# A change to a kernel

A Trainium2 kernel in Tile. Each change is traced through the code before it is run; then its result is given, and at the end why.

## The inputs

From the reference program:

~~~python
kernel_name = 'mk_gnn_resnorm_d4_gnn_r8_2c6a7d'
~~~

The reference program's inputs, by name, type and shape:

~~~text
x: float32 [12500, 32]
src: int32 [400000]
dst: int32 [400000]
edge_attr_2: float32 [400000, 2]
edge_attr_3: float32 [400000, 3]
edge_attr_5: float32 [400000, 5]
edge_weight: float32 [400000]
edge_weight1: float32 [400000, 1]
L0_gnn_W: float32 [6, 8, 8]
L1_gnn_weight: float32 [4, 4, 32, 32]
L2_gnn_g: float32 [32, 96]
L2_gnn_mu: float32 [3, 2]
L2_gnn_sigma: float32 [3, 2]
L2_gnn_root: float32 [32, 32]
L2_gnn_bias: float32 [32]
L3_gnn_w1: float32 [1, 64]
L3_gnn_b1: float32 [64]
L3_gnn_w2: float32 [64, 384]
L3_gnn_b2: float32 [384]
~~~

## The kernel

This version passes the check below. Parts that the changes do not touch are left out, as marked.

~~~python
import math
from contextlib import ExitStack, nullcontext
import concourse.bass as bass
import concourse.tile as tile
from concourse import mybir
from concourse.bass import ds
from concourse.masks import make_identity
from concourse._compat import with_exitstack
F32 = mybir.dt.float32
I32 = mybir.dt.int32
AF = mybir.ActivationFunctionType
ALU = mybir.AluOpType
AX = mybir.AxisListType
DVE = mybir.EngineType.DVE
SP = mybir.EngineType.SP
PSUM = bass.MemoryType.PSUM
DRAM = bass.MemoryType.DRAM
P = 128
F = 32
T = 5
G = 25
W = 64
B = 5
Q = 4
BN = 16
S3 = 3
LAG = 2
V = 16
EPS_LN = 1e-5
COMBOS = [(0, 0, 0), (0, 1, 1), (1, 0, 1), (1, 1, 0), (1, 1, 1), (2, 1, 1)]
def split(n):
    p = max(d for d in range(1, P + 1) if n % d == 0)
    return p, n // p
@with_exitstack
def kernel_body(
    ctx: ExitStack,
    tc: tile.TileContext,
    x_in: bass.AP,
    src_t: bass.AP,
    dst_t: bass.AP,
    src_n: bass.AP,
    dst_n: bass.AP,
    sh_t: bass.AP,
    ea2_t: bass.AP,
    ew_n: bass.AP,
    w0: bass.AP,
    w1: bass.AP,
    l2_g: bass.AP,
    l2_mu: bass.AP,
    l2_sigma: bass.AP,
    l2_root: bass.AP,
    l2_bias: bass.AP,
    l3_w1: bass.AP,
    l3_b1: bass.AP,
    l3_w2: bass.AP,
    l3_b2: bass.AP,
    cg_rows: bass.AP,
    cg_coef: bass.AP,
    out: bass.AP,
):
    nc = tc.nc
    N = x_in.shape[0]
    NG = src_t.shape[0]
    GT = G * T
    NS = NG * G
    SE = T * P
    PB, NB = split(N)
    PQ, RQ = split(NS)
    const = ctx.enter_context(tc.tile_pool(name="const", bufs=1))
    dram = ctx.enter_context(tc.tile_pool(name="dram", bufs=1, space=DRAM))
    ident = const.tile([P, P], F32, name="ident")
    make_identity(nc, ident)
    iota_s = const.tile([P, W], F32, name="iota_s")
    nc.gpsimd.iota(
        iota_s, pattern=[[1, W]], base=0, channel_multiplier=0, allow_small_or_imprecise_dtypes=True
    )
    psc = ctx.enter_context(tc.tile_pool(name="psc", bufs=1, space=PSUM))
    consts = psc.tile([P, W + P], F32, name="consts")
    iota_w, before_p = consts[:, 0:W], consts[:, W : W + P]
    nc.vector.tensor_copy(iota_w, iota_s)
    past = const.tile([P, 1], F32, name="past")
    nc.gpsimd.iota(
        past, pattern=[[0, 1]], base=N, channel_multiplier=1, allow_small_or_imprecise_dtypes=True
    )
    before = const.tile([P, P], F32, name="before")
# ... lines 86 to 96 left out
    eps_ln = const.tile([P, 1], F32, name="eps_ln")
    nc.vector.memset(eps_ln, EPS_LN)
    nodes = ctx.enter_context(tc.tile_pool(name="nodes", bufs=1))
    x_cur = nodes.tile([PB, NB, F], F32, name="x_cur")
    src_c = nodes.tile([P, GT], I32, name="src_c")
    rel_c = nodes.tile([P, G, T], F32, name="rel_c")
    base_c = nodes.tile([1, G], I32, name="base_c")
    def from_rows(queue, out, in_):
        p = PB // 16 * 16
        queue.dma_start(out[:p], in_[:p])
        if p < PB:
            queue.dma_start(out[p:], in_[p:])
    layer0 = ctx.enter_context(ExitStack())
    acc0 = layer0.enter_context(tc.tile_pool(name="acc0", bufs=1)).tile([124, 2, N + W], F32, name="acc0")
    nc.vector.memset(acc0, 0.0)
    xgs0 = layer0.enter_context(tc.tile_pool(name="xgs0", bufs=3))
    base_i = const.tile([1, NS], I32, name="base_i")
    src_all = const.tile([P, NG, GT], I32, name="src_all")
    rel_all = const.tile([P, NG, GT], F32, name="rel_all")
    wins_i = const.tile([1, NG], I32, name="wins_i")
    wide_i = const.tile([1, 1], I32, name="wide_i")
    nc.sync.dma_start(src_all, src_t.rearrange("n p g -> p n g"))
    with tc.tile_pool(name="pre", bufs=1) as pre:
        low_d = dram.tile([NS], F32, name="low_d")
        win_d = dram.tile([NS], I32, name="win_d")
        low = pre.tile([PQ, RQ], F32, name="low")
        low_i = pre.tile([PQ, RQ], I32, name="low_i")
        high_i = pre.tile([PQ, RQ], I32, name="high_i")
        dst_v = dst_n.rearrange("(q r e) -> q r e", r=RQ, e=SE)
        d_i = pre.tile([PQ, RQ, SE], I32, name="d_i")
        from_rows(nc.sync, d_i, dst_v)
        nc.vector.tensor_reduce(low_i, d_i, AX.X, ALU.min)
        nc.vector.tensor_reduce(high_i, d_i, AX.X, ALU.max)
        nc.vector.tensor_copy(low, low_i)
        span = pre.tile([PQ, RQ], I32, name="span")
        nc.vector.tensor_tensor(span, high_i, low_i, ALU.subtract)
        win = pre.tile([PQ, RQ], I32, name="win")
# ... lines 134 to 139 left out
        base_bc = pre.tile([P, NS], F32, name="base_bc")
        nc.sync.dma_start(base_bc, low_row.to_broadcast([P, NS]))
        nc.vector.tensor_copy(base_i, base_bc[0:1, :])
        dst_all = pre.tile([P, NG, GT], I32, name="dst_all")
# ... lines 144 to 150 left out
        win_row = pre.tile([1, NG, G], I32, name="win_row")
        nc.sync.dma_start(win_row, win_d.rearrange("(a n g) -> a n g", a=1, g=G))
        win_f = pre.tile([1, NG], F32, name="win_f")
        nc.vector.tensor_reduce(win_f, win_row, AX.X, ALU.max)
        nc.vector.tensor_scalar(wins_i, win_f, 1.0, None, op0=ALU.max)
        wide = pre.tile([1, 1], F32, name="wide")
        nc.vector.tensor_reduce(wide, win_f, AX.X, ALU.max)
        nc.vector.tensor_scalar(wide_i, wide, 1.0, None, op0=ALU.min)
    NT = NG * GT
    NM = N // 2
    rel_d = dram.tile([NT * P], F32, name="rel_d")
    pair_d = dram.tile([NT], I32, name="pair_d")
    mw_d = dram.tile([NT], F32, name="mw_d")
    most_d = dram.tile([NG], F32, name="most_d")
    over_i = const.tile([1, 1], I32, name="over_i")
    more_i = const.tile([1, NG], I32, name="more_i")
    nid = const.tile([P, 2], F32, name="nid")
    pid = const.tile([P, 1], I32, name="pid")
    nc.gpsimd.iota(pid, pattern=[[0, 1]], base=0, channel_multiplier=1)
    nc.vector.tensor_scalar(pid, pid, 4, None, op0=ALU.logical_shift_right)
    for h in range(2):
        nc.vector.tensor_scalar(nid[:, h : h + 1], pid, 2.0, float(h), op0=ALU.mult, op1=ALU.add)
    wc0 = const.tile([P, 2, F], F32, name="wc0")
    wc1 = const.tile([Q * F, 16, F], F32, name="wc1")
    root = const.tile([Q * F, Q * F], F32, name="root")
# ... lines 176 to 179 left out
    wc2 = const.tile([96, F], F32, name="wc2")
    for k in range(3):
        nc.sync.dma_start(wc2[k * F : (k + 1) * F, :], l2_g[:, k * F : (k + 1) * F])
    bias_bc = const.tile([P, F], F32, name="bias_bc")
    nc.sync.dma_start(bias_bc, l2_bias.rearrange("(a o) -> a o", a=1).to_broadcast([P, F]))
    mu_bc = const.tile([P, 6], F32, name="mu_bc")
# ... lines 186 to 188 left out
    isg_bc = const.tile([P, 6], F32, name="isg_bc")
# ... lines 190 to 193 left out
    nc.vector.tensor_tensor(isg_bc, isg_bc, isg_bc, ALU.mult)
    nc.vector.tensor_scalar(isg_bc, isg_bc, 1e-15, None, op0=ALU.add)
    nc.vector.reciprocal(isg_bc, isg_bc)
    hw = const.tile([P, 1], F32, name="hw")
    hb = const.tile([P, 1], F32, name="hb")
    for h0 in (0, 64):
        nc.sync.dma_start(hw[h0 : h0 + 64], l3_w1.rearrange("a h -> h a"))
        nc.sync.dma_start(hb[h0 : h0 + 64], l3_b1.rearrange("(h a) -> h a", a=1))
    wr = const.tile([P, 3, 8, 16], F32, name="wr")
    b2r = const.tile([P, 3, 8, 16], F32, name="b2r")
    wc3 = const.tile([80, F], F32, name="wc3")
    wc3s = const.tile([P, F], F32, name="wc3s")
    nc.vector.memset(wc3, 0.0)
    nc.vector.memset(wc3s, 0.0)
    for f in range(3):
        nc.sync.dma_start(wc3[24 * f : 24 + 24 * f, 8:F], ident[0:24, 0:24])
    nc.sync.dma_start(wc3[72:80, 0:8], ident[0:8, 0:8])
    nc.vector.tensor_reduce(
        wc3s[:, 0:8], ident.rearrange("p (u j) -> p u j", j=16), AX.X, ALU.add
    )
    cent = const.tile([P, 4], F32, name="cent")
    for k in range(4):
        nc.vector.memset(cent[:, k : k + 1], -1.0 + 2.0 * k / 3.0)
    with (
        tc.tile_pool(name="wpre", bufs=1) as wpre,
        tc.tile_pool(name="wps", bufs=2, space=PSUM) as wps,
    ):
        rows = wpre.tile([8, 248], F32, name="rows")
        nc.sync.dma_start(rows, cg_rows)
        coef = wpre.tile([P, 2, 6, 3], F32, name="coef")
        nc.sync.dma_start(coef, cg_coef.rearrange("c p i k -> p c i k"))
        wm = wpre.tile([8, 6, 8], F32, name="wm")
        nc.sync.dma_start(wm, w0.rearrange("i m o -> m i o"))
        nc.vector.memset(wc0, 0.0)
        for c, n in ((0, 124), (1, 124)):
            pw = wps.tile([P, 6, 8], F32, name="pw")
            nc.tensor.matmul(
                pw[:n].rearrange("p i o -> p (i o)"),
                rows[:, c * 124 : c * 124 + n],
                wm.rearrange("m i o -> m (i o)"),
                start=True,
                stop=True,
            )
            we = wpre.tile([P, 6, 8], F32, name="we")
            nc.vector.tensor_copy(we[:n], pw[:n])
            for idx, (_, _, lo) in enumerate(COMBOS):
                for k in range(3 if lo else 1):
                    to = wc0[:n, c, 8 + k : F : 3] if lo else wc0[:n, c, 0:8]
                    nc.vector.scalar_tensor_tensor(
                        to, we[:n, idx, :], coef[:n, c, idx, k : k + 1], to, op0=ALU.mult, op1=ALU.add
                    )
        w2s = wpre.tile([P, 384], F32, name="w2s")
        b2s = wpre.tile([P, 384], F32, name="b2s")
# ... lines 247 to 251 left out
        ca = 0.5 / math.sqrt(math.pi)
        c0 = ca / math.sqrt(3.0)
        c1 = 1.0 / math.sqrt(8.0 * math.pi)
        c2 = 1.0 / math.sqrt(24.0 * math.pi)
        tmp = wpre.tile([P, 8, 8], F32, name="tmp")
        for w, r in ((w2s, wr), (b2s, b2r)):
            r00 = w[:, 0:64].rearrange("h (u v) -> h u v", v=8)
            r01 = w[:, 64:128].rearrange("h (u v) -> h u v", v=8)
# ... lines 260 to 263 left out
            nc.vector.scalar_tensor_tensor(
                r[:, 0, :, 8:16], r11[:, 0], n1 * c0, tmp, op0=ALU.mult, op1=ALU.add
            )
            nc.vector.tensor_scalar(tmp, r11[:, 2], -n1 * c2, None, op0=ALU.mult)
            nc.vector.tensor_scalar(r[:, 1, :, 0:8], r11[:, 1], n1 * c1, None, op0=ALU.mult)
            nc.vector.scalar_tensor_tensor(
                r[:, 1, :, 8:16], r11[:, 0], n1 * c0, tmp, op0=ALU.mult, op1=ALU.add
            )
            nc.vector.tensor_scalar(r[:, 2, :, 0:8], r00, n0 * ca, None, op0=ALU.mult)
            nc.vector.tensor_scalar(r[:, 2, :, 8:16], r01, n0 * ca, None, op0=ALU.mult)
    from_rows(nc.sync, x_cur, x_in.rearrange("(p c) f -> p c f", c=NB))
    x_dram = [x_in, None] + [dram.tile([N, F], F32, name=f"x{i}") for i in (2, 3)]
    hot_d = dram.tile([NS, P, T, W], F32, name="hot_d")
    fr_d = dram.tile([NG, P, GT * 9], F32, name="fr_d")
    basis_d = dram.tile([NG, 16, GT, P], F32, name="basis_d")
    y_d = dram.tile([NM + 8, 16, 2 * F], F32, name="y_d")
    sums = [dram.tile([N + P, F], F32, name=f"sums{t}") for t in range(T)]
    ZC = max(d for d in range(1, 513) if (N + P) * F // P % d == 0)
    def edge_pass(layer, pools, acc, prepare, product, chunks, xg_psum=False):
        io, work, ps_agg, ps_x, xgs = pools
        nch = len(chunks)
        rows = chunks[0][1] - chunks[0][0]
        def begin(i):
            rel = rel_all[:, i, :].rearrange("p (g t) -> p g t", t=T)
            return src_all[:, i, :], rel, base_i[:, i * G : (i + 1) * G], prepare(i, True)
        batch = [None]
        def gathered(s, begun):
            if not xg_psum:
                xg = work.tile([P, T, F], F32, name="xg", bufs=6)
            else:
                if s % B == 0:
                    batch[0] = xgs.tile([P, B, T, F], F32, name="xg", bufs=3)
                xg = batch[0][:, s % B]
            src = begun[0]
            for t in range(T):
                nc.gpsimd.indirect_dma_start(
                    out=xg[:, t, :],
                    out_offset=None,
                    in_=x_dram[layer],
                    in_offset=bass.IndirectOffsetOnAxis(
                        ap=src[:, s * T + t : s * T + t + 1], axis=0
                    ),
                )
            return xg
        def one_hot(i, s, begun, first):
            hot = work.tile([P, T, W], F32, name="hot", bufs=8 if layer == 0 else 4)
            kept = hot_d[ds(i * G + s, 1)].rearrange("a p t w -> (a p) t w")
            if first and layer == 3:
                nc.sync.dma_start(hot, kept)
                return hot
            nc.vector.tensor_tensor(
                hot,
                iota_w[:, None, :].to_broadcast([P, T, W]),
                begun[1][:, s, :, None].to_broadcast([P, T, W]),
                ALU.is_equal,
            )
            if first and layer == 0:
                nc.sync.dma_start(kept, hot)
            return hot
        if layer == 3:
            agg3 = ps_agg.tile([P, 2, W], F32, name="agg3")
            nc.vector.memset(agg3, 0.0)
        def aggregate3(msg_big, hot):
            msg, big = msg_big
            by_tile = big.rearrange("p (t o) u j -> p t o (u j)", o=4)
            for t in range(S3):
                nc.tensor.matmul(
                    agg3[:, 1, :], by_tile[:, t, 3, :], hot[:, t, :], start=(t == 0), stop=(t == S3 - 1)
                )
            for k, t in enumerate([*range(S3, T), *range(S3)]):
                n = 72 if t < S3 else 80
                nc.tensor.matmul(
                    agg3[:n, 0, :],
                    msg[:, t, 24 : 24 + n],
                    hot[:, t, :],
                    start=(k == 0),
                    stop=(k == T - 1),
                    skip_group_check=True,
                )
            return agg3
        def aggregate(prod, hot):
            if layer == 3:
                return aggregate3(prod, hot)
            agg = ps_agg.tile([rows, nch, W], F32, name="agg")
            for c, (a, b) in enumerate(chunks):
                for t in range(T):
                    nc.tensor.matmul(
                        agg[:, c, :],
                        prod[:, t, a:b],
                        hot[:, t, :],
                        start=(t == 0),
                        stop=(t == T - 1),
                    )
            return agg
        def add_up(s, begun, agg, adds):
            with tc.issue_after(adds[-1].ins) if adds else nullcontext():
                at = nc.values_load(
                    begun[2][0:1, s : s + 1],
                    engines=[DVE],
                    min_val=0,
                    max_val=N,
                    skip_runtime_bounds_check_because="a target's index or N, by the min below",
                )
            cols = acc[:, :, ds(at, W)]
            adds.append(nc.vector.tensor_tensor(cols, cols, agg, ALU.add))
        def run(groups, first=True):
            adds, sums = [], []
            for i, s, begun in groups:
                xg = gathered(s, begun)
                if xg_psum:
                    xp = ps_x.tile([P, T, F], F32, name="xp")
                    nc.scalar.copy(xp, xg)
                    xg = xp
                hot = one_hot(i, s, begun, first)
                prod, made = product(begun[3], i, s, xg)
                sums.append((s, begun, aggregate(prod, hot)))
                if len(sums) > LAG:
                    add_up(*sums.pop(0), adds)
                    tc.add_manual_dep(
# ... lines 383 to 386 left out
                        ),
                        reason="order of VectorE's work",
                    )
            for sum_ in sums:
                add_up(*sum_, adds)
        def run_ahead(groups, first=True):
            front, radial, multiply, reduce = product
            groups = iter(groups)
            adds = []
            def begin_group(g):
                if g is None:
                    return None
                i, s, begun = g
                hot = one_hot(i, s, begun, first)
                st = front(begun[3], i, s, gathered(s, begun))
                return g, hot, st, radial(st)
            ahead = begin_group(next(groups, None))
            last = None
            while ahead:
                (i, s, begun), hot, st, pr = ahead
                big = multiply(st, pr)
                ahead = begin_group(next(groups, None))
                red = reduce(st, big)
                if last:
                    add_up(*last, adds)
                last = s, begun, aggregate(red, hot)
            add_up(*last, adds)
        if isinstance(product, tuple):
            run = run_ahead
        def turns():
            begun = begin(0)
            for i in range(NG):
                now = begun
                for s in range(G):
                    if s == G // 2 and i + 1 < NG:
                        begun = begin(i + 1)
                    yield i, s, now
        run(turns())
        wide = nc.values_load(
            wide_i[0:1, 0:1],
            min_val=0,
            max_val=1,
            skip_runtime_bounds_check_because="0 or 1, by the min above",
        )
        with tc.If(wide > 0):
# ... lines 432 to 451 left out
    def by_rows(ps, sb, cols, name):
        px = ps.tile([Q * F, P], F32, name=f"px_{name}")
        nc.tensor.transpose(
            px[:, :PB], cols.rearrange("p c f -> p (c f)"), ident[:PB, :PB]
        )
        xT = sb.tile([Q * F, P], F32, name=f"xT_{name}")
        nc.scalar.copy(xT[:, :PB], px[:, :PB])
        return xT
    def node_pass(layer, acc=None, weights=None, own=None, more=None, bufs=2):
        with (
            tc.tile_pool(name=f"np{layer}", bufs=1) as npool,
            tc.tile_pool(name=f"npb{layer}", bufs=bufs) as nbp,
            tc.tile_pool(name=f"nps{layer}", bufs=2, space=PSUM) as nps,
            tc.tile_pool(name=f"npz{layer}", bufs=1, space=PSUM) as npz,
        ):
            if layer == 2:
                cnt = npool.tile([PB, NB, 1], F32, name="cnt")
# ... lines 469 to 474 left out
            for b0 in range(0, NB, BN):
# ... lines 476 to 478 left out
                z = nbp.tile([PB, BN, F], F32, name="z")[:, :n, :]
                if layer == 1:
                    for t in range(T):
                        part = nbp.tile([PB, BN, F], F32, name="part", bufs=2 * T)[:, :n, :]
# ... lines 483 to 489 left out
                else:
                    pz = npz.tile([PB, BN // Q, P], F32, name="pz")
                    for q in range(n // Q):
                        ps = nps.tile([P, P], F32, name="ps")
# ... lines 494 to 503 left out
                        sT = nbp.tile([P, P], F32, name="sT")
# ... lines 505 to 514 left out
                m = nbp.tile([PB, BN, 1], F32, name="m")[:, :n, :]
# ... lines 516 to 519 left out
                v = nbp.tile([PB, BN, 1], F32, name="v")[:, :n, :]
# ... lines 521 to 529 left out
    def layer_pools(es, layer, agg_bufs=3, x_bufs=2, xgs=None):
        io = es.enter_context(tc.tile_pool(name=f"io{layer}", bufs=2))
        work = es.enter_context(tc.tile_pool(name=f"work{layer}", bufs=2))
        ps_agg = es.enter_context(tc.tile_pool(name=f"agg{layer}", bufs=agg_bufs, space=PSUM))
        ps_x = es.enter_context(tc.tile_pool(name=f"xp{layer}", bufs=x_bufs, space=PSUM)) if x_bufs else None
        return io, work, ps_agg, ps_x, xgs or work
    if True:
      with ExitStack() as es:
        pools = layer_pools(es, 0, agg_bufs=4, xgs=xgs0)
        io, work = pools[:2]
        ps_b = es.enter_context(tc.tile_pool(name="psb", bufs=1, space=PSUM))
        def basis_rows(i):
            u = io.tile([P, GT, 2], F32, name="u")
            nc.sync.dma_start(u, ea2_t[i])
            d = io.tile([P, GT * 2, 4], F32, name="d", bufs=1)
# ... lines 545 to 553 left out
            basis = io.tile([P, GT * 16], F32, name="basis", bufs=1)
# ... lines 555 to 561 left out
            for b0 in range(0, GT, 32):
                pb = ps_b.tile([P, 4, P], F32, name="pb")
                bs = work.tile([P, 4, P], F32, name="bs", bufs=2)
# ... lines 565 to 579 left out
        def windows(i):
            t_i = io.tile([GT, P], I32, name="t_i", bufs=1)
            nc.sync.dma_start(t_i, dst_n.rearrange("(n q e) -> n q e", q=GT, e=P)[i])
            pair = io.tile([GT, 1], I32, name="pair", bufs=1)
            even = io.tile([GT, 1], I32, name="even", bufs=1)
            top = io.tile([GT, 1], I32, name="top", bufs=1)
# ... lines 586 to 591 left out
            rel_p = io.tile([GT, P], F32, name="rel_p", bufs=1)
# ... lines 593 to 598 left out
            mw = io.tile([GT, 1], F32, name="mw", bufs=1)
            nc.vector.tensor_copy(mw, top)
            nc.sync.dma_start(mw_d[turn].rearrange("(q r) -> q r", r=1), mw)
        def zero_fill(i):
            zero = io.tile([P, ZC], F32, name="zero", bufs=1)
            nc.vector.memset(zero, 0.0)
            if i < T:
                row = sums[i].rearrange("n f -> (n f)").rearrange("(p r c) -> p r c", p=P, c=ZC)
                nc.sync.dma_start(row, zero[:, None, :].to_broadcast([P, row.shape[1], ZC]))
            elif i == T:
                past_y = y_d[NM : NM + 8].rearrange("m k f -> (m k) f")
                nc.sync.dma_start(past_y, zero[:, 0 : 2 * F])
        def prepare0(i, first):
            sh = io.tile([P, GT, 9], F32, name="sh")
            nc.sync.dma_start(sh, sh_t[i])
            if first:
                basis_rows(i)
                windows(i)
                if 1 <= i <= T + 1:
                    zero_fill(i - 1)
            return sh
        def product0(sh, i, s, xg):
            prod = work.tile([P, T, 248], F32, name="prod")
# ... lines 622 to 636 left out
      with (
          tc.tile_pool(name="yio", bufs=4) as yio,
          tc.tile_pool(name="ypx", bufs=1, space=PSUM) as ypx,
          tc.tile_pool(name="ypy", bufs=3, space=PSUM) as ypy,
      ):
          def table(b0, b1):
              for c0 in range(b0, b1, Q):
                  xT = by_rows(ypx, yio, x_cur[:, c0 : c0 + Q, :], "y")
                  ys = yio.tile([PB, Q // 2, 16, 2, F], F32, name="ys")
                  for c in range(Q):
                      y = ypy.tile([PB, 16, F], F32, name="y")
# ... lines 648 to 666 left out
    def sums_of(es, layer, rows, side, pieces=1):
        pool = es.enter_context(tc.tile_pool(name=f"acc{layer}", bufs=1, side=side))
        return pool.tile([rows, pieces, N + W], F32, name=f"acc{layer}")
    layer2 = ctx.enter_context(ExitStack())
    acc2 = sums_of(layer2, 2, 97, "right")
    with ExitStack() as es:
        io = es.enter_context(tc.tile_pool(name="io1", bufs=2))
        one = es.enter_context(tc.tile_pool(name="one1", bufs=1))
        work = es.enter_context(tc.tile_pool(name="work1", bufs=2))
        ps_e = es.enter_context(tc.tile_pool(name="pse", bufs=2, space=PSUM))
        ps_m = es.enter_context(tc.tile_pool(name="psm", bufs=2, space=PSUM))
        ps_s = es.enter_context(tc.tile_pool(name="pss", bufs=1, space=PSUM))
        ps_r = es.enter_context(tc.tile_pool(name="psr1", bufs=1, space=PSUM))
        def load_pairs(i, to):
            nc.sync.dma_start(to, pair_d[ds(i * GT, GT)].rearrange("(a t) -> a t", a=1))
        def after(ins, other):
            tc.add_manual_dep(
                ins.ins,
                other.ins.name,
                mybir.DependencyInfo(mybir.DependencyClass.Sync, mybir.DependencyReason.DATA),
                reason="one wait for what several would be waited for",
            )
        src_2 = ps_s.tile([P, 2, G, T], F32, name="src_2")
        def turn1(i, pairs, ids, first=False):
# ... lines 691 to 694 left out
            spare = io.tile([P, G, T], F32, name="spare")
# ... lines 696 to 698 left out
            def head(s):
                bas = work.tile([P, T, P], F32, name="bas", bufs=3)
# ... lines 701 to 706 left out
                rel = work.tile([P, T, P], F32, name="rel", bufs=3)
                nc.sync.dma_start(rel.rearrange("p t e -> p (t e)"), spread(rel_d, s))
                rel_p = ps_r.tile([P, T, P], F32, name="rel_p")
                nc.scalar.copy(rel_p, rel)
                return bas, rel_p
            def spread(of, s):
                e0 = i * (G * SE) + s * SE
                return of[ds(e0, SE)].rearrange("(a e) -> a e", a=1).to_broadcast([P, SE])
            ahead = head(0)
            for s in range(G):
                if s % B == 0:
                    adds = work.tile([P, B, T, F], F32, name="adds", bufs=3)
                    tos = work.tile([P, B, T], I32, name="tos", bufs=3)
# ... lines 720 to 722 left out
                bm = work.tile([P, 2, T, P], F32, name="bm")
# ... lines 724 to 729 left out
                yw = work.tile([P, T, 2 * F], F32, name="yw", bufs=4)
# ... lines 731 to 741 left out
                pe = ps_e.tile([P, T, F], F32, name="pe")
# ... lines 743 to 751 left out
                msg = work.tile([P, T, F], F32, name="msg", bufs=3)
                nc.scalar.copy(msg, pe)
                row = work.tile([P, T, P], I32, name="row", bufs=3)
                nc.sync.dma_start(row.rearrange("p t e -> p (t e)"), spread(src_n, s))
                same = work.tile([P, T, P], F32, name="same", bufs=3)
# ... lines 757 to 759 left out
                dup = work.tile([P, T, P], F32, name="dup")
# ... lines 761 to 763 left out
                later = work.tile([P, T], F32, name="later")
                nc.vector.tensor_reduce(later, dup, AX.X, ALU.max)
                to_f = work.tile([P, T], F32, name="to_f")
                nc.vector.tensor_tensor(to_f, later, spare[:, s, :], ALU.mult)
                to_i = nc.vector.tensor_tensor(to, to_f, src_f[:, s, :], ALU.add)
                pm = ps_m.tile([P, T, F], F32, name="pm")
# ... lines 770 to 786 left out
        for i in range(NG):
            pairs = io.tile([1, GT], I32, name="pairs")
            load_pairs(i, pairs)
            turn1(i, pairs, nid, first=i == 0)
            if i == 1:
                mw = one.tile([NG, GT], F32, name="mw")
                nc.sync.dma_start(mw, mw_d.rearrange("(n g) -> n g", g=GT))
                most = one.tile([NG, 1], F32, name="most")
                nc.vector.tensor_reduce(most, mw, AX.X, ALU.max)
                nc.sync.dma_start(most_d.rearrange("(n a) -> n a", a=1), most)
                more = one.tile([1, NG], F32, name="more")
                nc.sync.dma_start(more, most_d.rearrange("(a n) -> a n", a=1))
                over_f = one.tile([1, 1], F32, name="over_f")
# ... lines 800 to 810 left out
        pairs_c = one.tile([1, GT], I32, name="pairs_c")
        nid_c = one.tile([P, 2], F32, name="nid_c")
        with tc.If(over > 0):
            with tc.For_i(0, NG, 1) as i:
# ... lines 815 to 822 left out
                with tc.For_i(0, n_more, 1):
                    nc.vector.tensor_scalar(
                        pairs_c, pairs_c, float(V // 2), float(NM), op0=ALU.add, op1=ALU.min
                    )
                    nc.vector.tensor_scalar(nid_c, nid_c, float(V), None, op0=ALU.add)
                    turn1(i, pairs_c, nid_c)
    node_pass(1)
    with ExitStack() as sums_es:
      own = sums_es.enter_context(tc.tile_pool(name="own", bufs=1)).tile([PB, NB, F], F32, name="own")
      with ExitStack() as es:
        pools = layer_pools(es, 2)
        io, work = pools[:2]
        one = es.enter_context(tc.tile_pool(name="one2", bufs=1))
        prods = [one.tile([P, T, 97], F32, name=f"prod{i}") for i in range(3)]
        for prod in prods:
            nc.vector.memset(prod[:, :, 96:97], 1.0)
        with tc.tile_pool(name="ownp", bufs=1, space=PSUM) as ownp:
            for c0 in range(0, NB, Q):
                xT = by_rows(ownp, io, x_cur[:, c0 : c0 + Q, :], "own")
                pr = ownp.tile([PB, Q, F], F32, name="pr")
                nc.tensor.matmul(
                    pr.rearrange("p c f -> p (c f)"), xT[:, :PB], root, start=True, stop=True
                )
                to = own[:, c0 : c0 + Q, :]
                nc.vector.tensor_tensor(to, x_cur[:, c0 : c0 + Q, :], pr, ALU.add)
                nc.vector.tensor_tensor(
                    to, to, bias_bc[:PB, None, :].to_broadcast([PB, Q, F]), ALU.add
                )
        def prepare2(i, first):
            u = io.tile([P, GT, 2], F32, name="u")
            nc.sync.dma_start(u, ea2_t[i])
            d = io.tile([P, GT, 3, 2], F32, name="d")
# ... lines 855 to 867 left out
            gauss = io.tile([P, GT, 3], F32, name="gauss")
            nc.vector.tensor_reduce(gauss, d, AX.X, ALU.add)
            nc.scalar.activation(gauss, gauss, AF.Exp, scale=-0.5)
            if first:
                frames(i)
            return gauss
        def frames(i):
            sh = io.tile([P, GT, 9], F32, name="sh", bufs=1)
            nc.sync.dma_start(sh, sh_t[i])
            rv = sh[:, :, 1:4]
            sq = io.tile([P, GT, 3], F32, name="sq", bufs=1)
            nc.vector.tensor_tensor(sq, rv, rv, ALU.mult)
            nr = io.tile([P, GT, 1], F32, name="nr", bufs=1)
            nc.vector.tensor_reduce(nr, sq, AX.X, ALU.add)
            nc.scalar.activation(nr, nr, AF.Sqrt)
            nc.vector.reciprocal(nr, nr)
            fr = io.tile([P, GT, 3, 3], F32, name="fr", bufs=1)
            q, e2, e1 = (fr[:, :, k, :] for k in range(3))
            nc.vector.tensor_tensor(q[:, :, 0:2], rv[:, :, 1:3], nr.to_broadcast([P, GT, 2]), ALU.mult)
            nc.vector.tensor_tensor(q[:, :, 2:3], rv[:, :, 0:1], nr, ALU.mult)
            ns = io.tile([P, GT, 1], F32, name="ns", bufs=1)
            nc.vector.tensor_scalar(ns, q[:, :, 2:3], 0.0, -2.0, op0=ALU.is_ge, op1=ALU.mult)
            nc.vector.tensor_scalar(ns, ns, 1.0, None, op0=ALU.add)
            g = io.tile([P, GT, 1], F32, name="g", bufs=1)
            nc.vector.tensor_tensor(g, q[:, :, 2:3], ns, ALU.subtract)
            nc.vector.reciprocal(g, g)
            m = io.tile([P, GT, 3], F32, name="m", bufs=1)
# ... lines 895 to 899 left out
            nc.vector.tensor_tensor(e1[:, :, 0:2], m[:, :, 0:2], ns.to_broadcast([P, GT, 2]), ALU.mult)
            nc.vector.tensor_scalar(e1[:, :, 0:1], e1[:, :, 0:1], 1.0, None, op0=ALU.add)
            nc.vector.tensor_tensor(e1[:, :, 2:3], q[:, :, 0:1], ns, ALU.mult)
            nc.vector.tensor_scalar(e2[:, :, 0:1], m[:, :, 1:2], -1.0, None, op0=ALU.mult)
# ... lines 904 to 907 left out
            nc.sync.dma_start(
                fr_d[ds(i, 1)].rearrange("a p (e k) -> (a p) e k", k=9), fr.rearrange("p e f i -> p e (f i)")
            )
        def product2(gauss, i, s, xg):
            prod = prods[s % 3]
            made = nc.vector.tensor_tensor(
                prod[:, :, 0:96].rearrange("p t (k f) -> p t k f", f=F),
                gauss[:, s * T : (s + 1) * T, :, None].to_broadcast([P, T, 3, F]),
                xg[:, :, None, :].to_broadcast([P, T, 3, F]),
                ALU.mult,
            )
            return prod, made
        edge_pass(2, pools, acc2, prepare2, product2, [(0, 97)], xg_psum=True)
      node_pass(2, acc2, [wc2], own=own)
    layer2.close()
    with ExitStack() as sums_es:
      acc3 = sums_of(sums_es, 3, P, "left", 2)
      with ExitStack() as es:
        pools = layer_pools(es, 3, agg_bufs=1, x_bufs=0)
        nc.vector.memset(acc3[:, 0, :], 0.0)
        nc.gpsimd.memset(acc3[:, 1, :], 0.0)
        io, work = pools[:2]
        ps_r = es.enter_context(tc.tile_pool(name="psr", bufs=3, space=PSUM))
        batches = [(t, min(t + 2, T)) for t in range(0, T, 2)]
        R3 = 3 * 128
        one = es.enter_context(tc.tile_pool(name="one3", bufs=1))
        dists = [one.tile([P, 3, P], F32, name=f"dist{i}") for i in range(4)]
        for d in dists:
            nc.vector.memset(d, 0.0)
        for _ in range(3):
            pr = ps_r.tile([P, 2, 512], F32, name="pr")
            for k in range(2):
                nc.tensor.matmul(
                    pr[:, k, :R3],
                    ident[0:64, :],
                    wr[0:64].rearrange("h o u j -> h (o u j)"),
                    start=True,
                    stop=True,
                )
        fas = []
        def by_kind(pr):
            return bass.AP(
                pr.tensor,
                pr.offset,
                [list(pr.ap[0]), list(pr.ap[1]), [128, 2], [128, 2], [16, 8], [1, 16]],
            )
        def prepare3(i, first):
            if not first:
                fas.clear()
            fr = io.tile([P, GT, 3, 3], F32, name="fr")
            nc.sync.dma_start(
                fr.rearrange("p e f i -> p e (f i)"), fr_d[ds(i, 1)].rearrange("a p (e k) -> (a p) e k", k=9)
            )
            return fr
        def front3(fr, i, s, xg):
            dist = dists[s % 2]
            ew = ew_n[ds(i * (G * SE) + s * SE, SE)].rearrange("(a t e) -> a t e", a=1, e=P)
            for k in range(2):
                some = ew[:, k::2, :]
                nc.sync.dma_start(
                    dist[64 * k : 64 * k + 64, : some.shape[1], :],
                    some.to_broadcast([64, some.shape[1], P]),
                )
            h = work.tile([P, 3, P], F32, name="h", bufs=4)
            h_i = nc.scalar.activation(h, dist, AF.Relu, bias=hb, scale=hw)
            if len(fas) > 1:
                tc.add_manual_dep(
                    h_i.ins,
                    fas[-2].ins.name,
                    mybir.DependencyInfo(mybir.DependencyClass.NoSync, mybir.DependencyReason.SCHED_ONLY),
                    reason="order of ScalarE's work",
                )
            frs = fr[:, s * T : (s + 1) * T]
            v = xg[:, :, 8:F].rearrange("p t (v i) -> p t v i", i=3)
            tv = work.tile([P, T, 3, 8, 3], F32, name="tv")
            nc.vector.tensor_tensor(
                tv,
                v[:, :, None].to_broadcast([P, T, 3, 8, 3]),
                frs[:, :, :, None, :].to_broadcast([P, T, 3, 8, 3]),
                ALU.mult,
            )
            fa = work.tile([P, T, 4, 16], F32, name="fa", bufs=3)
            nc.vector.tensor_reduce(fa[:, :, 0:3, 8:16], tv, AX.X, ALU.add)
            nc.scalar.copy(
                fa[:, :, 0:4:3, 0:8], xg[:, :, None, 0:8].to_broadcast([P, T, 2, 8])
            )
            nc.scalar.copy(fa[:, :, 3, 8:16], fa[:, :, 0, 8:16])
            nc.scalar.copy(fa[:, :, 1, 0:8], fa[:, :, 2, 8:16])
            fas.append(nc.scalar.mul(fa[:, :, 2, 0:8], fa[:, :, 1, 8:16], -1.0))
            return h, frs, fa
        def radial3(st):
            h = st[0]
            prs = []
            for a, b in batches:
                pr = ps_r.tile([P, 2, 512], F32, name="pr")
                nc.scalar.copy(
                    pr[:, : b - a, :R3],
                    b2r.rearrange("p o u j -> p (o u j)")[:, None, :].to_broadcast([P, b - a, R3]),
                )
                for k in range(b - a):
                    nc.tensor.matmul(
                        pr[:, k, :R3],
                        h[64 * k : 64 * k + 64, a // 2, :],
                        wr[64 * k : 64 * k + 64].rearrange("h o u j -> h (o u j)"),
                        start=False,
                        stop=True,
                        skip_group_check=True,
                    )
                prs.append(pr)
            return prs
        def multiply3(st, prs):
            fa = st[2].rearrange("p t o j -> p (t o) j")
            big = work.tile([P, T * 4, 8, 16], F32, name="big")
            for (a, b), pr in zip(batches, prs):
                n = b - a
                nc.vector.tensor_tensor(
                    big[:, a * 4 : b * 4].rearrange("p (t a b) u j -> p t a b u j", a=2, b=2),
                    by_kind(pr[:, :n, :]),
                    fa[:, a * 4 : b * 4, None, :]
                    .to_broadcast([P, n * 4, 8, 16])
                    .rearrange("p (t a b) u j -> p t a b u j", a=2, b=2),
                    ALU.mult,
                )
            return big
        def reduce3(st, big):
            frs = st[1]
            msg = work.tile([P, T, 104], F32, name="msg")
            kinds = big.rearrange("p (t o) u j -> p t (o u) j", o=4)
            nc.vector.tensor_reduce(msg[:, :, 0:24], kinds[:, :, 0:24], AX.X, ALU.add)
            nc.vector.tensor_reduce(msg[:, S3:, 96:104], kinds[:, S3:, 24:32], AX.X, ALU.add)
            nc.vector.tensor_tensor(
                msg[:, :, 24:96].rearrange("p t (o u i) -> p t o u i", o=3, i=3),
                msg[:, :, 0:24].rearrange("p t (o u) -> p t o u", u=8)[:, :, :, :, None]
                .to_broadcast([P, T, 3, 8, 3]),
                frs[:, :, :, None, :].to_broadcast([P, T, 3, 8, 3]),
                ALU.mult,
            )
            return msg, big
        edge_pass(3, pools, acc3, prepare3, (front3, radial3, multiply3, reduce3), [(24, 104)])
      node_pass(3, acc3, [wc3, wc3s])
def _cg_coeff(j1, m1, j2, m2, j3, m3):
    if m3 != m1 + m2:
        return 0.0
    f = math.factorial
    vmin = max(0, j2 - j3 - m1, j1 + m2 - j3)
    vmax = min(j1 + j2 - j3, j1 - m1, j2 + m2)
    pref = (2 * j3 + 1) * f(j3 + j1 - j2) * f(j3 - j1 + j2) * f(j1 + j2 - j3) / f(j1 + j2 + j3 + 1)
    pref *= f(j3 + m3) * f(j3 - m3) * f(j1 - m1) * f(j1 + m1) * f(j2 - m2) * f(j2 + m2)
# ... lines 1056 to 1064 left out
    def qmat(l):
        q = np.zeros((2 * l + 1, 2 * l + 1), dtype=np.complex128)
        for m in range(-l, 0):
            q[l + m, l + abs(m)] = 1 / np.sqrt(2)
            q[l + m, l - abs(m)] = -1j / np.sqrt(2)
        q[l, l] = 1.0
        for m in range(1, l + 1):
            q[l + m, l + abs(m)] = (-1) ** m / np.sqrt(2)
            q[l + m, l - abs(m)] = 1j * (-1) ** m / np.sqrt(2)
        return (-1j) ** l * q
# ... lines 1075 to 1081 left out
def _layer0_tables():
# ... lines 1083 to 1085 left out
    for r in range(248):
        a, f = (r // F, r % F) if r < 128 else (4 + (r - 128) // 24, 8 + (r - 128) % 24)
        le, i = (0, 0) if a == 0 else (1, a - 1) if a < 4 else (2, a - 4)
        ln, m, j = (0, f, 0) if f < 8 else (1, (f - 8) // 3, (f - 8) % 3)
        rows[m, r] = 1.0
        for idx, (e, n, lo) in enumerate(COMBOS):
            if (e, n) == (le, ln):
                coef[r // 124, r % 124, idx, : 2 * lo + 1] = _so3_cg(e, n, lo)[i, j]
    return rows, coef
def kernel(**inputs):
# ... lines 1096 to 1098 left out
    a = {k: np.asarray(v) for k, v in inputs.items()}
    n_nodes, n_edges = a["x"].shape[0], a["src"].shape[0]
    turns = n_edges // (G * T * P)
    def by_tile(v):
        v = v.reshape(turns, G * T, P, *v.shape[1:])
        return np.ascontiguousarray(np.swapaxes(v, 1, 2))
    rows, coef = _layer0_tables()
    arrays = {
        "x_in": a["x"],
        "src_t": by_tile(a["src"]),
        "dst_t": by_tile(a["dst"]),
        "src_n": a["src"],
        "dst_n": a["dst"],
        "sh_t": by_tile(
            np.concatenate([a["edge_weight1"], a["edge_attr_3"], a["edge_attr_5"]], axis=1)
        ),
        "ea2_t": by_tile(a["edge_attr_2"]),
        "ew_n": a["edge_weight"],
        "w0": a["L0_gnn_W"],
# ... lines 1118 to 1130 left out
    arrays = {f"in_{k}": np.ascontiguousarray(v) for k, v in arrays.items()}
    nc = bacc.Bacc("TRN2", target_bir_lowering=False, num_devices=1)
    args = [
        nc.dram_tensor(k, v.shape, mybir.dt.from_np(v.dtype), kind="ExternalInput").ap()
        for k, v in arrays.items()
    ]
    args.append(nc.dram_tensor("out_0", (n_nodes, F), F32, kind="ExternalOutput").ap())
# ... lines 1138 to 1142 left out
~~~

## The check

Each version is built for the chip and then run in the instruction-level simulator with its race detector on. The run must end, and the outputs must be finite and agree with the reference within bounds. A version can fail by a data race, a semaphore race, a deadlock, NaN or inf, wrong values, a read of memory that it has not written, or a refusal by the build. The simulator fills memory that was never written with NaN and refuses most reads of bytes that still belong to an earlier tile. Tile gives a tile its slot at its first write; tiles of one tag take their slots in the order in which the code first writes them, while other ready work may be reordered; a deadlock over slots is found when the kernel is built.

## Change 1, to the kernel above

~~~diff
--- before.py
+++ after.py
@@ -23,7 +23,6 @@
 B = 5
 Q = 4
 BN = 16
-S3 = 3
 LAG = 2
 V = 16
 EPS_LN = 1e-5
@@ -75,7 +74,7 @@
         iota_s, pattern=[[1, W]], base=0, channel_multiplier=0, allow_small_or_imprecise_dtypes=True
     )
     psc = ctx.enter_context(tc.tile_pool(name="psc", bufs=1, space=PSUM))
-    consts = psc.tile([P, W + P], F32, name="consts")
+    consts = psc.tile([P, 512], F32, name="consts")
     iota_w, before_p = consts[:, 0:W], consts[:, W : W + P]
     nc.vector.tensor_copy(iota_w, iota_s)
     past = const.tile([P, 1], F32, name="past")
@@ -201,13 +200,12 @@
         nc.sync.dma_start(hb[h0 : h0 + 64], l3_b1.rearrange("(h a) -> h a", a=1))
     wr = const.tile([P, 3, 8, 16], F32, name="wr")
     b2r = const.tile([P, 3, 8, 16], F32, name="b2r")
-    wc3 = const.tile([80, F], F32, name="wc3")
+    wc3 = const.tile([72, F], F32, name="wc3")
     wc3s = const.tile([P, F], F32, name="wc3s")
     nc.vector.memset(wc3, 0.0)
     nc.vector.memset(wc3s, 0.0)
     for f in range(3):
         nc.sync.dma_start(wc3[24 * f : 24 + 24 * f, 8:F], ident[0:24, 0:24])
-    nc.sync.dma_start(wc3[72:80, 0:8], ident[0:8, 0:8])
     nc.vector.tensor_reduce(
         wc3s[:, 0:8], ident.rearrange("p (u j) -> p u j", j=16), AX.X, ALU.add
     )
@@ -321,24 +319,21 @@
                 nc.sync.dma_start(kept, hot)
             return hot
         if layer == 3:
-            agg3 = ps_agg.tile([P, 2, W], F32, name="agg3")
-            nc.vector.memset(agg3, 0.0)
+            agg3s = ps_agg.tile([P, 2, 2, W], F32, name="agg3")
+            nc.vector.memset(agg3s, 0.0)
+            turn3 = [0]
         def aggregate3(msg_big, hot):
             msg, big = msg_big
+            agg3 = agg3s[:, turn3[0] % 2]
+            turn3[0] += 1
             by_tile = big.rearrange("p (t o) u j -> p t o (u j)", o=4)
-            for t in range(S3):
+            for t in range(T):
                 nc.tensor.matmul(
-                    agg3[:, 1, :], by_tile[:, t, 3, :], hot[:, t, :], start=(t == 0), stop=(t == S3 - 1)
-                )
-            for k, t in enumerate([*range(S3, T), *range(S3)]):
-                n = 72 if t < S3 else 80
+                    agg3[:, 1, :], by_tile[:, t, 3, :], hot[:, t, :], start=(t == 0), stop=(t == T - 1)
+                )
+            for t in range(T):
                 nc.tensor.matmul(
-                    agg3[:n, 0, :],
-                    msg[:, t, 24 : 24 + n],
-                    hot[:, t, :],
-                    start=(k == 0),
-                    stop=(k == T - 1),
-                    skip_group_check=True,
+                    agg3[:72, 0, :], msg[:, t, 24:96], hot[:, t, :], start=(t == 0), stop=(t == T - 1)
                 )
             return agg3
         def aggregate(prod, hot):
@@ -927,16 +922,16 @@
         nc.vector.memset(acc3[:, 0, :], 0.0)
         nc.gpsimd.memset(acc3[:, 1, :], 0.0)
         io, work = pools[:2]
-        ps_r = es.enter_context(tc.tile_pool(name="psr", bufs=3, space=PSUM))
-        batches = [(t, min(t + 2, T)) for t in range(0, T, 2)]
+        ps_r = es.enter_context(tc.tile_pool(name="psr", bufs=2, space=PSUM))
+        batches = [(0, 3), (3, T)]
         R3 = 3 * 128
         one = es.enter_context(tc.tile_pool(name="one3", bufs=1))
         dists = [one.tile([P, 3, P], F32, name=f"dist{i}") for i in range(4)]
         for d in dists:
             nc.vector.memset(d, 0.0)
-        for _ in range(3):
-            pr = ps_r.tile([P, 2, 512], F32, name="pr")
-            for k in range(2):
+        for _ in range(2):
+            pr = ps_r.tile([P, 3, 512], F32, name="pr")
+            for k in range(3):
                 nc.tensor.matmul(
                     pr[:, k, :R3],
                     ident[0:64, :],
@@ -963,11 +958,13 @@
             dist = dists[s % 2]
             ew = ew_n[ds(i * (G * SE) + s * SE, SE)].rearrange("(a t e) -> a t e", a=1, e=P)
             for k in range(2):
-                some = ew[:, k::2, :]
-                nc.sync.dma_start(
-                    dist[64 * k : 64 * k + 64, : some.shape[1], :],
-                    some.to_broadcast([64, some.shape[1], P]),
-                )
+                some = ew[:, 0::2, :]
+                if k == 0:
+                    nc.sync.dma_start(dist[0:64], some.to_broadcast([64, 3, P]))
+                    continue
+                some = ew[:, 1:4:2, :]
+                nc.sync.dma_start(dist[64:P, 0:2, :], some.to_broadcast([64, 2, P]))
+                nc.sync.dma_start(dist[64:P, 2:3, :], ew[:, 4:5, :].to_broadcast([64, 1, P]))
             h = work.tile([P, 3, P], F32, name="h", bufs=4)
             h_i = nc.scalar.activation(h, dist, AF.Relu, bias=hb, scale=hw)
             if len(fas) > 1:
@@ -977,7 +974,11 @@
                     mybir.DependencyInfo(mybir.DependencyClass.NoSync, mybir.DependencyReason.SCHED_ONLY),
                     reason="order of ScalarE's work",
                 )
-            frs = fr[:, s * T : (s + 1) * T]
+            f0 = W + P + (s % 4) * T * 9
+            nc.scalar.copy(
+                consts[:, f0 : f0 + T * 9], fr[:, s * T : (s + 1) * T].rearrange("p t f i -> p (t f i)")
+            )
+            frs = consts[:, f0 : f0 + T * 9].rearrange("p (t f i) -> p t f i", f=3, i=3)
             v = xg[:, :, 8:F].rearrange("p t (v i) -> p t v i", i=3)
             tv = work.tile([P, T, 3, 8, 3], F32, name="tv")
             nc.vector.tensor_tensor(
@@ -999,20 +1000,22 @@
             h = st[0]
             prs = []
             for a, b in batches:
-                pr = ps_r.tile([P, 2, 512], F32, name="pr")
+                pr = ps_r.tile([P, 3, 512], F32, name="pr")
                 nc.scalar.copy(
                     pr[:, : b - a, :R3],
                     b2r.rearrange("p o u j -> p (o u j)")[:, None, :].to_broadcast([P, b - a, R3]),
                 )
-                for k in range(b - a):
-                    nc.tensor.matmul(
-                        pr[:, k, :R3],
-                        h[64 * k : 64 * k + 64, a // 2, :],
-                        wr[64 * k : 64 * k + 64].rearrange("h o u j -> h (o u j)"),
-                        start=False,
-                        stop=True,
-                        skip_group_check=True,
-                    )
+                for t in range(a, b):
+                    pieces = [(t % 2, 0, R3)] if t < T - 1 else [(0, 0, R3 // 2), (1, R3 // 2, R3)]
+                    for k, c0, c1 in pieces:
+                        nc.tensor.matmul(
+                            pr[:, t - a, c0:c1],
+                            h[64 * k : 64 * k + 64, t // 2, :],
+                            wr[64 * k : 64 * k + 64].rearrange("h o u j -> h (o u j)")[:, c0:c1],
+                            start=False,
+                            stop=True,
+                            skip_group_check=True,
+                        )
                 prs.append(pr)
             return prs
         def multiply3(st, prs):
@@ -1031,10 +1034,9 @@
             return big
         def reduce3(st, big):
             frs = st[1]
-            msg = work.tile([P, T, 104], F32, name="msg")
+            msg = work.tile([P, T, 96], F32, name="msg")
             kinds = big.rearrange("p (t o) u j -> p t (o u) j", o=4)
             nc.vector.tensor_reduce(msg[:, :, 0:24], kinds[:, :, 0:24], AX.X, ALU.add)
-            nc.vector.tensor_reduce(msg[:, S3:, 96:104], kinds[:, S3:, 24:32], AX.X, ALU.add)
             nc.vector.tensor_tensor(
                 msg[:, :, 24:96].rearrange("p t (o u i) -> p t o u i", o=3, i=3),
                 msg[:, :, 0:24].rearrange("p t (o u) -> p t o u", u=8)[:, :, :, :, None]
~~~

### Trace

1. Hunks in order.
 - `S3` is deleted.
 - `consts` grows from 192 to 512 fp32 columns.
 - `wc3` shrinks from 80 to 72 rows and loses its identity DMA into rows 72:80.
 - `agg3` becomes `agg3s` [P, 2, 2, W] with a Python counter `turn3`; both groups run over all T tiles, into 128 and 72 partitions.
 - `ps_r` goes from 3 buffers of 2 banks to 2 buffers of 3 banks; batches become (0,3) and (3,5).
 - The `dist` loads are rewritten, with tile 4 also in partitions 64:128.
 - `frs` moves from a slice of `fr` to a PSUM copy in `consts`, slot `s % 4`.
 - `radial3` splits the matmul of t=4 into two column halves on two row halves.
 - `msg` shrinks to 96 columns and one reduction is dropped.

2. Names and PSUM space. All printed uses of `S3` are removed. `consts` is 512 × 4 = 2048 bytes, exactly one bank. In layer 3, `psc` takes 1 bank, `agg3s` takes 256 × 4 = 1024 bytes and so 1 bank, and `ps_r` takes 2 × 3 = 6. The total is 8 × 2048 = 16384 bytes per partition, which is the whole PSUM. `x_bufs=0` opens no `ps_x`. It fits.

3. `wc3`. The loop writes rows 0:24, 24:48 and 48:72, columns 8:32, after the memset, so all 72 rows are written. How `node_pass` slices the weights is in lines left out. Rows 72:128 of piece 0 of `agg3s` are zero from the memset and the 72-partition matmul leaves their data alone, so acc3 stays finite there.

4. Scalar channels. Formerly tiles 3 and 4 sent kind 3 through `msg[..., 96:104]`. Now `by_tile[:, t, 3, :]` covers t=0..4 in piece 1, and `wc3s` sums groups of 16. That accounts for all five tiles, so the dropped reduction has no reader left.

5. `agg3s` flags. Does a `start` clear an open group's bits? Within a trip, group [:,1,:] runs start at t=0 to stop at t=4, then the 72-partition group runs. Trips 0, 1, 2 use halves 0, 1, 0 of one bank. `add_up` of trip n on VectorE sits, in code order, between aggregate n and aggregate n+1, and all touch one bank of one tensor; Tile orders pairs of different engines on a bank. So trip n+1's groups open after trip n's are read. Cleared bits lose no data. No fault.

6. `pr` seeds. The two priming trips write with `start=True` columns 0:384 of all 3 banks of both slots, setting the bits. ScalarE then copies `b2r`, and `start=False` matmuls add. The Trainium skill's PSUM page says engine writes leave the bits alone, so the add holds. `n` is 3 then 2; `fa[:, 0:12]` and `fa[:, 12:20]` match `(t a b)` with a=b=2.

7. `dist`. k=0 loads tiles 0, 2, 4 into partitions 0:64. k=1 loads tiles 1, 3 into slots 0, 1 and tile 4 into slot 2 of 64:128. For t=4 both pieces read `h[..., 2, :]`, which holds tile 4 in both halves. Columns 0:192 and 192:384 together cover R3. Lines filling the second halves of `w2s` are left out, but odd tiles already use `wr[64:128]`. The values are consistent.

8. Row tiles. For t=4 both pieces write `pr[:, 1, ...]`, one bank, from contraction rows 0:64 and 64:128. The Trainium skill's PSUM page states that different row tiles cannot access one bank at once and that software must order them. Tile gives two TensorE instructions queue order only. t=3 (rows 64:128) writes bank 0 of that tile, so only the t=4 pair meets. Their columns are disjoint. This is a possible bank conflict on the chip; whether the simulator's detector flags row tiles is not shown. It stays open.

9. `frs` legality. Offsets are 192, 237, 282, 327, and the last ends at 372, below 512. ScalarE may write fp32 to PSUM. `tv` takes `v` from SBUF (`xg_psum` is False in layer 3) and `frs` from PSUM; the second product takes `msg` from SBUF and `frs`. Each has one PSUM input, which is legal. ScalarE writes beside VectorE reads of this bank are ordered by Tile.

10. `frs` lifetime. Is a slot rewritten while an earlier slab needs it? `run_ahead` does `big = multiply(st, pr)`, then `ahead = begin_group(...)`, then `red = reduce(st, big)`. So front of the next slab comes before reduce of the current one.
 - Trip s=0: slot 0; the next front writes slot 1, then reduce reads slot 0. Correct.
 - Trip s=12: slot 0; the next writes slot 1. Correct.
 - Trip s=24: 24 % 4 = 0, slot 0. `turns` then yields (i+1, 0), with slot 0 % 4 = 0. `front3` copies group i+1's frames into columns 192:237, and only then does `reduce3` of slab 24 read `frs = st[1]`, the same columns.

11. Does anything save slab 24? `st[1]` is a view of `consts`, not a copy. Tile keeps the code order of these two accesses to the same columns: the write of (i+1, 0) precedes the read, so the read waits for it. Every schedule therefore rotates slab 24's messages with other edges' frames. In the old code `frs` was a slice of `fr`, whose two buffers cover this. `dist` also repeats index 0 there, but `h` of slab 24 was already computed from it in its own front, so that reuse is harmless.

12. Extent. `zero_fill` is called for i up to T + 1 to clear all `sums` and `y_d[NM : NM + 8]`, so there are several groups. In each but the last, 640 of 16000 edges get back-rotated with a wrong frame. The vector part `msg[:, :, 24:96]` is finite but wrong; kind 3 is untouched. The error goes through acc3 and `node_pass(3)` to the output.

13. Weighing. Certain on every schedule is the overwritten frame slot at each group boundary, giving finite, wrong outputs. Possible is the row-tile conflict of step 8, which would be reported earlier if the detector models it. The build should succeed and the run should end; the likely failure is disagreement with the reference.

Verdict before the run: it gives wrong values (chance of passing: 4 in 100).

### Result

The version failed with a data race.

~~~text
PsumBankConflict: PSUM bank conflict (core 0): PE WRITE(pr_99269) and the earlier PE WRITE(pr_99269) both use PSUM bank 6, partitions 0-31, and nothing orders them: the earlier instruction is PE instruction #19688 and engine PE is only synchronized with PE instructions through #19683. PSUM collision: two Tensor Engine matmuls from different row tiles (stationary operands at SBUF partitions 0 and 64, tiling mode 64x128) write the same PSUM bank quadrant (partitions 0-127 and 0-127) without ordering. The PE array runs different row tiles of one tiling mode concurrently; on trn2 this is NRT error 1004 (PSUM_COLLISION) at 4 or more fp32 columns per matmul and silently wrong sums at 1-2 columns.
Prior Instruction I-99272 :  PE Matmult out=[dt.float32@pr_99269_set+512:[[1536, 128], [1, 192]]] in=[dt.float32@wr_179_set:[[384, 64], [1, 192]], dt.float32@h_99253_set+256:[[384, 64], [1, 128]]] start_tensor_calc=False stop_tensor_calc=True tile_size=(64, 128) tile_position=(0, 0) 
Current Instruction I-99273 :  PE Matmult out=[dt.float32@pr_99269_set+704:[[1536, 128], [1, 192]]] in=[dt.float32@wr_179_set+24768:[[384, 64], [1, 192]], dt.float32@h_99253_set+24832:[[384, 64], [1, 128]]] start_tensor_calc=False stop_tensor_calc=True tile_size=(64, 128) tile_position=(64, 0)  update:S[PE_49]+=3
~~~

## Why change 1 failed

Another version passed the same check. Against the failing version:

~~~diff
--- before.py
+++ after.py
@@ -933,19 +933,19 @@
             pr = ps_r.tile([P, 3, 512], F32, name="pr")
             for k in range(3):
                 nc.tensor.matmul(
-                    pr[:, k, :R3],
+                    pr[:, k, :].rearrange("p (a c) -> p a c", a=4),
                     ident[0:64, :],
-                    wr[0:64].rearrange("h o u j -> h (o u j)"),
+                    wr[0:64, 0:1].rearrange("h o u j -> h o (u j)").to_broadcast([64, 4, P]),
                     start=True,
                     stop=True,
                 )
         fas = []
-        def by_kind(pr):
-            return bass.AP(
-                pr.tensor,
-                pr.offset,
-                [list(pr.ap[0]), list(pr.ap[1]), [128, 2], [128, 2], [16, 8], [1, 16]],
-            )
+        frames3 = [0]
+        def step_of(a):
+            return 512 if a == 0 else 2 * 512 - R3 // 2
+        def tiles_of(pr, a, b, dims):
+            return bass.AP(pr.tensor, pr.offset, [list(pr.ap[0]), [step_of(a), b - a], *dims])
+        by_kind = [[128, 2], [128, 2], [16, 8], [1, 16]]
         def prepare3(i, first):
             if not first:
                 fas.clear()
@@ -974,7 +974,8 @@
                     mybir.DependencyInfo(mybir.DependencyClass.NoSync, mybir.DependencyReason.SCHED_ONLY),
                     reason="order of ScalarE's work",
                 )
-            f0 = W + P + (s % 4) * T * 9
+            f0 = W + P + frames3[0] % 4 * T * 9
+            frames3[0] += 1
             nc.scalar.copy(
                 consts[:, f0 : f0 + T * 9], fr[:, s * T : (s + 1) * T].rearrange("p t f i -> p (t f i)")
             )
@@ -1002,14 +1003,16 @@
             for a, b in batches:
                 pr = ps_r.tile([P, 3, 512], F32, name="pr")
                 nc.scalar.copy(
-                    pr[:, : b - a, :R3],
+                    tiles_of(pr, a, b, [[1, R3]]),
                     b2r.rearrange("p o u j -> p (o u j)")[:, None, :].to_broadcast([P, b - a, R3]),
                 )
+                flat = pr.rearrange("p k c -> p (k c)")
                 for t in range(a, b):
                     pieces = [(t % 2, 0, R3)] if t < T - 1 else [(0, 0, R3 // 2), (1, R3 // 2, R3)]
                     for k, c0, c1 in pieces:
+                        at = (t - a) * step_of(a)
                         nc.tensor.matmul(
-                            pr[:, t - a, c0:c1],
+                            flat[:, at + c0 : at + c1],
                             h[64 * k : 64 * k + 64, t // 2, :],
                             wr[64 * k : 64 * k + 64].rearrange("h o u j -> h (o u j)")[:, c0:c1],
                             start=False,
@@ -1025,7 +1028,7 @@
                 n = b - a
                 nc.vector.tensor_tensor(
                     big[:, a * 4 : b * 4].rearrange("p (t a b) u j -> p t a b u j", a=2, b=2),
-                    by_kind(pr[:, :n, :]),
+                    tiles_of(pr, a, b, by_kind),
                     fa[:, a * 4 : b * 4, None, :]
                     .to_broadcast([P, n * 4, 8, 16])
                     .rearrange("p (t a b) u j -> p t a b u j", a=2, b=2),
~~~

The fault is in `pieces = [(t % 2, 0, R3)] if t < T - 1 else [(0, 0, R3 // 2), (1, R3 // 2, R3)]`. For t=4 it issues two matmuls, one on row tile 0 and one on row tile 64. Both go to `pr[:, t - a, c0:c1]` with t − a = 1.

The message names the pair: `pr_99269_set+512` and `+704`, 192 columns each. Columns 512 to 896 all lie in the tile's second bank (512 to 1024). Disjoint columns do not help. TensorE queue order does not order row tiles, and PE is synchronized only through #19683 while the earlier matmul is #19688.

The repair sets `step_of(3)` to 2 · 512 − 192 = 832. The halves become 832:1024 and 1024:1216, two banks. The seed copy and `multiply3` follow the same step. The priming matmuls now cover all 512 columns of each bank, because the first half takes columns 320 to 512 of its bank, and beyond column 384 a clear bit would make a `start=False` matmul overwrite the seed.

This cures the conflict. A chip would be harmed: the Trainium skill's PSUM page measured error 1004 for such writes at 4 or more columns.

The trace in hindsight. Step 8 reached the exact pair and bank, then said "It stays open" and called the conflict possible, because whether the detector models row tiles "is not shown". The check runs with the race detector on, and the PSUM page left the ordering to software. With no wait printed between the two adjacent matmuls, the step could have closed as a fault of the kernel.

Step 13 then ranked the frame slot above it, although `radial3` meets the conflict in the first slab and the slot is overwritten only at a group boundary. Step 13 itself said that a modelled conflict would be reported earlier.

The frame fault of steps 10 to 12 follows from the code: 24 % 4 and 0 % 4 pick the same columns, rewritten before `reduce3` reads them. Its wrong values were not run. The passing version lacks it, because `frames3[0]` keeps counting across groups.

In the earlier passing kernel `pr[:, k, :R3]` gave each row tile its own bank.

To carry over. When a matmul is split over row tiles, compute the PSUM bank of each piece; different row tiles of one tiling mode that write the same quadrant need different banks or an explicit ordering, and disjoint columns or TensorE queue order do not suffice.
